# A change to a kernel

A Trainium2 kernel in raw Bass. Each change is traced through the code before it is run; then its result is given, and at the end why.

## The inputs

From the reference program:

~~~python
kernel_name = 'mk_seq_preln_d1_jaxref_r4_95ad8f'
~~~

The reference program's inputs, by name, type and shape:

~~~text
L0_attn_hidden_states: float32 [1, 2048, 512]
L0_attn_Wq: float32 [512, 512]
L0_attn_Wk: float32 [512, 512]
L0_attn_Wv: float32 [512, 512]
L0_attn_Wb: float32 [512, 8]
L0_attn_conv_q: float32 [512, 4]
L0_attn_conv_k: float32 [512, 4]
L0_attn_conv_v: float32 [512, 4]
L0_attn_norm_w: float32 [64]
L0_attn_Wo: float32 [512, 512]
L0_ffn_gate_w: float32 [16, 512]
L0_ffn_expert_up_w: float32 [16, 704, 512]
L0_ffn_expert_down_w: float32 [16, 512, 352]
L0_ffn_shared_up_w: float32 [1408, 512]
L0_ffn_shared_down_w: float32 [512, 704]
~~~

## The kernel

This version passes the check below. Parts that the changes do not touch are left out, as marked.

~~~python
from contextlib import ExitStack
import concourse.bass as bass
from concourse import mybir
F32 = mybir.dt.float32
I32 = mybir.dt.int32
ALU = mybir.AluOpType
ACT = mybir.ActivationFunctionType
AX = mybir.AxisListType
P = 128
T, D = 2048, 512
H, DH = 8, 64
NT = T // P
DC = D // P
HH = H // 2
TAPS = 4
HALO = TAPS - 1
LEVELS = 6
E = 16
LN_EPS, L2_EPS, RMS_EPS = 1e-5, 1e-6, 1e-5
I = 352
IC = [P, P, I - 2 * P]
UPW = DC * 2 * I
DNW = len(IC) * D
B = 32
# ... lines 25 to 35 left out
        self.v, self.par = v, par
def wait_tile(eng, sem, tile, per_tile=1, k=None):
    k = per_tile if k is None else k
    eng.wait_ge(sem, tile.v * per_tile + k)
def wait_before(eng, sem, tile, per_tile=1, back=1):
    if isinstance(tile.v, int) and tile.v < back:
        return
    eng.wait_ge(sem, (tile.v - (back - 1)) * per_tile)
class Chain:
    def __init__(self, eng, sem, per_tile):
        self.eng, self.sem, self.n, self.k = eng, sem, per_tile, 0
    def begin(self, tile):
        assert self.k in (0, self.n), (self.k, self.n)
        self.tile, self.k = tile, 0
        self.started = not (isinstance(tile.v, int) and tile.v == 0)
    def done(self, ins):
        ins.then_inc(self.sem, 1)
        self.k += 1
        return self.k
    def wait(self, k=None):
# ... lines 56 to 61 stand in the diff
    step(a(0), b(1), None, None)
    step(b(1), a(2), a(0), None)
    step(a(2), b(3), b(1), a(0))
    step(b(3), a(4), a(2), b(1))
    with eng.Fori(4, NT - 2, 2) as i:
        step(a(i), b(i + 1), b(i - 1), a(i - 2))
        step(b(i + 1), a(i + 2), a(i), b(i - 1))
    step(a(NT - 2), b(NT - 1), b(NT - 3), a(NT - 4))
# ... lines 70 to 76 stand in the diff
        return es.enter_context(nc.semaphore(name))
    ident = sb("ident", [P, P])
    causal = sb("causal", [P, P])
    xor_i, xor_j = sb("xor_i", [P, P], I32), sb("xor_j", [P, P], I32)
    scratch = sb("scratch", [P, 5, P])
    dist, dist_lo, dist_up, ge_a, ge_b = (scratch[:, i] for i in range(5))
    zeros = scratch[:, 0:D // P].rearrange("p c n -> p (c n)")
# ... lines 84 to 88 left out
    w3 = sb("w3", [P, 3, DC, D])
    wb = sb("wb", [P, DC, H])
    cw = sb("cw", [P, 3 * DC, TAPS])
    nw = sb("nw", [P, 1])
    wo = sb("wo", [P, DC, D])
    gw = sb("gw", [P, DC, E])
# ... lines 95 to 102 left out
    tok = sb("tok", [P, 2, D])
    sq = sb("sq", [P, 2, D])
    ss, rqk = sb("ss", [P, 2 * H]), sb("rqk", [P, 2 * H])
    qn = sb("qn", [P, D])
    kn = [sb(f"kn{i}", [P, D]) for i in range(2)]
    nkb = sb("nkb", [P, D])
    vb = [sb(f"vb{i}", [P, D]) for i in range(2)]
    QT, KT, KBT = ([sb(f"{n}{i}", [P, DC, P]) for i in range(2)] for n in ("QT", "KT", "KBT"))
    TiT, PT = ([sb(f"{n}{i}", [P, HH, P]) for i in range(2)] for n in ("TiT", "PT"))
    AB, A5 = ([sb(f"{n}{i}", [P, HH, P]) for i in range(2)] for n in ("AB", "A5"))
    A6 = [sb(f"A6_{i}", [DH, HH, DH]) for i in range(2)]
# ... lines 114 to 123 stand in the diff
    x2n = sb("x2n", [P, D])
    x2g = sb("x2g", [P, DC, P])
    x2r = [sb(f"x2r{i}", [P, D]) for i in range(2)]
    wsh = sb("wsh", [P, UPW + DNW])
    ssg, sa = sb("ssg_t", [P, len(IC), P]), sb("sa_t", [P, len(IC), P])
    def bank(name):
# ... lines 130 to 135 stand in the diff
        "shared_w_loaded", "sh_gate_psum", "sh_silu", "sh_up_psum", "sh_gated", "sh_down_psum", "sh_added"))
    s_st2 = [sem(f"acc_stored{i}") for i in range(2)]
    (s_xload, s_wload, s_wo, s_iota, s_const, s_masks, s_wos, s_S0,
     s_stats, s_r1, s_xn, s_xTp, s_xnT, s_proj, s_raw, s_conv, s_sil, s_bp, s_th, s_beta, s_nbeta,
     s_tokp, s_tok, s_sq, s_vb, s_ss, s_rqk, s_knorm, s_back, s_qkT,
     s_D1, s_AT, s_T0, s_PT, s_Y, s_Ys, s_Z, s_T, s_Rp, s_R, s_Up, s_U, s_Op, s_O, s_Sp, s_S,
     s_so, s_ro, s_on, s_oTp, s_oT, s_yp, s_x2, s_r2, s_x2n, s_x2Tp, s_x2nT, s_lgp, s_lg,
     c_dF, c_dD, c_dB, c_aF, c_init) = (sem(n) for n in (
# ... lines 144 to 166 left out
    def over_heads(ap):
        return ap.unsqueeze(2).to_broadcast([P, H, DH])
    def by_half(buf, hf):
        return buf[:, :].rearrange("p (n f d) -> p f n d", f=2, d=DH)[:, hf]
    def settle(eng):
        eng.nop(nofuse=True)
        eng.wait_ge(s_const, 5)
    def over_mats(ap):
        return ap.unsqueeze(1).to_broadcast([P, HH, P])
    def over_stack(ap):
        return ap.unsqueeze(1).to_broadcast([P, HH, B])
    with nc.Block() as block:
# ... lines 179 to 208 stand in the diff
                if old:
                    wait_tile(sp, s_hacc, old)
                    sp.dma_start(av[old.v], x2r[old.par][:, :]).then_inc(s_st2[old.par], 16)
            run_tiles(sp, step)
            for par in range(2):
                sp.wait_ge(s_st2[par], 16 * NT // 2)
        @block.gpsimd
        def _(pool):
# ... lines 217 to 250 left out
            def o_rnorm(t):
                wait_tile(pool, s_so, t)
                wait_before(pool, s_on, t)
# ... lines 254 to 258 left out
            def t64_blocks(t, hf):
# ... lines 260 to 262 left out
                for b in range(2):
                    rows = slice(B * b, B * b + B)
                    pool.tensor_copy(T64[hf][rows, :, B * b:B * b + B], Tst[hf][rows, :, :]).then_inc(s_T64, 1)
# ... lines 266 to 281 left out
        def _(act):
# ... lines 283 to 314 left out
            def back_copy(t, i):
# ... lines 316 to 318 left out
                act.activation(dst[:, :, :], mats(pF[i % 2][:, :]), ACT.Copy,
                               scale=DH ** -0.5 if i == 0 else 1.0).then_inc(s_qkT, 1)
            def ab_copy(t, hf):
# ... lines 322 to 324 left out
                for b in range(BLOCKS):
                    rows = slice(B * b, B * b + B)
                    act.activation(AB[hf][rows, :, rows], mats(pZ[hf][rows, :])[:, :, rows], ACT.Copy).then_inc(s_AB, 1)
            def a56_copy(t, hf):
                wait_before(act, s_Z, t, 2 * LEVELS)
                for b in (0, 2):
                    rows, cols = slice(B * b, B * b + B), slice(B * b + B, B * b + 2 * B)
                    act.activation(A5[hf][rows, :, cols], mats(pZ[hf][rows, :])[:, :, cols], ACT.Copy).then_inc(s_AT, 1)
                act.activation(A6[hf][:, :, :], mats(pZ[hf][0:DH, :])[:, :, DH:P], ACT.Copy).then_inc(s_AT, 1)
            def y_copy(t, k, hf):
# ... lines 335 to 341 left out
                elif k == 5:
                    for b in (1, 3):
                        rows, cols = slice(B * b, B * b + B), slice(B * (b - 1), B * b)
                        act.activation(Y5[hf][rows, :, cols], stack(pY[hf][rows, :]), ACT.Copy).then_inc(s_Ys, 1)
                else:
                    act.activation(Y6[hf][DH:P, :, :], mats(pY[hf][DH:P, :])[:, :, 0:DH], ACT.Copy)\
                       .then_inc(s_Ys, 1)
            def u_copy(t):
                wait_tile(act, s_Up, t)
                wait_before(act, s_Sp, t)
                act.activation(U[:, :, :, :], pZT[0][:, :].rearrange("p (f n d) -> p f n d", f=2, d=DH), ACT.Copy)\
# ... lines 353 to 359 stand in the diff
                    act.activation(by_half(osq, hf), o, ACT.Square).then_inc(s_O, 1)
            def oT_copy(t):
                wait_tile(act, s_oTp, t)
                wait_before(act, s_yp, t)
# ... lines 364 to 369 left out
            def keep_x2n(t):
                wait_tile(act, s_x2n, t)
                act.activation(xall[:, t.v, :], x2n[:, :], ACT.Copy).then_inc(s_xkeep, 1)
            def shared_silu(t):
                wait_tile(act, s_hg, t)
                wait_before(act, s_ha, t)
                act.activation(ssg[:, :, :], mats(pZ[0][:, 0:len(IC) * P]), ACT.Silu).then_inc(s_hs, 1)
# ... lines 377 to 420 left out
        def _(pe):
# ... lines 422 to 424 left out
                for c in range(DC):
                    mm = pe.transpose(pF[0][:, c * P:(c + 1) * P], xn[:, c * P:(c + 1) * P], ident[:, :])
                mm.then_inc(s_xTp, 1)
# ... lines 428 to 433 stand in the diff
                    wait_tile(pe, s_xnT, t)
                for c in range(DC):
                    for k in range(DC):
                        mm = pe.matmul(pF[(i + 1) % 2][:, c * P:(c + 1) * P], w3[:, i, k, c * P:(c + 1) * P],
                                       xnT[:, k, :], start=(k == 0), stop=(k == DC - 1))
# ... lines 439 to 444 stand in the diff
                mm.then_inc(s_bp, 1)
            def to_tokens(t, i):
                wait_tile(pe, s_sil, t, 3, i + 1)
# ... lines 448 to 468 left out
            def gram(t, hf):
# ... lines 470 to 474 left out
                for n in range(HH):
                    rows, cols = slice(DH * hf, DH * hf + DH), slice(n * P, (n + 1) * P)
# ... lines 477 to 527 left out
            def state_out(t):
# ... lines 529 to 533 left out
                for hf in range(2):
                    rows = slice(DH * hf, DH * hf + DH)
# ... lines 536 to 547 left out
            def outputs(t, old):
# ... lines 549 to 551 left out
                for hf in range(2):
                    rows = slice(DH * hf, DH * hf + DH)
# ... lines 554 to 558 left out
                for hf in range(2):
                    rows = slice(DH * hf, DH * hf + DH)
# ... lines 561 to 565 left out
            def oT_turn(t, nxt):
                wait_tile(pe, s_on, t)
# ... lines 568 to 572 left out
                mm.then_inc(s_oTp, 1)
            def out_proj(t, nxt):
                wait_tile(pe, s_oT, t)
                if isinstance(t.v, int) and t.v == 0:
                    pe.wait_ge(s_wos, DC)
# ... lines 578 to 583 left out
                mm.then_inc(s_yp, 1)
# ... lines 585 to 599 left out
            def shared_up(t, part):
                if isinstance(t.v, int) and t.v == 0:
                    pe.wait_ge(s_wsh, 3 * 16)
                for c in range(len(IC)):
                    for k in range(DC):
                        lo = 2 * I * k + I * part + P * c
                        mm = pe.matmul(pZ[part][:, c * P:(c + 1) * P], wsh[:, lo:lo + P], x2g[:, k, :],
                                       start=(k == 0), stop=(k == DC - 1))
                mm.then_inc((s_hg, s_hu)[part], 1)
# ... lines 609 to 620 left out
            def shared_down(t, newer):
                wait_tile(pe, s_ha, t)
                if newer:
                    wait_tile(pe, s_x2nT, newer)
                for c in range(len(IC)):
# ... lines 626 to 632 stand in the diff
                if t:
                    gram(t, 0)
                    gram(t, 1)
                    stack_a(t, 0)
# ... lines 637 to 699 left out
        def _(dve):
# ... lines 701 to 709 left out
            for b in range(BLOCKS):
                rows = slice(B * b, B * b + B)
                dve.tensor_copy(dist_st[rows, :], dist_lo[rows, rows]).then_inc(c_init, 1)
                dve.tensor_copy(ident_st[rows, :], ident[rows, rows]).then_inc(c_init, 1)
# ... lines 714 to 724 left out
                    n += 1
            dve.wait_ge(c_init, n)
            dve.memset(zeros, 0.0).then_inc(s_zero, 1)
# ... lines 728 to 737 stand in the diff
                    dve.wait_ge(s_xload, 16 if t.v == 0 else 4 * 16)
                fr.wait(0)
                wait_before(dve, s_xn, t)
                settle(dve)
                a = fr.done(dve.bn_stats(st1[:, :], xall[:, t.v, :]))
                fr.wait(a)
                settle(dve)
                b = fr.done(dve.bn_aggr(mv1[:, :], st1[:, :]))
                fr.wait(b)
                wait_before(dve, s_r1, t)
                dve.tensor_scalar(ve1[:, :], mv1[:, 1:2], LN_EPS, None, ALU.add).then_inc(s_stats, 1)
# ... lines 749 to 753 left out
            def conv(t, i, half):
# ... lines 755 to 762 left out
                for j in range(TAPS - 1):
                    for c in cs:
                        fr.wait(last[c])
                        ins = dve.scalar_tensor_tensor(out=acc[:, c, :], in0=raw[:, c, j:j + P],
# ... lines 767 to 772 left out
            def betas(t):
# ... lines 774 to 778 left out
                dve.tensor_scalar(beta[:, :], th[:, :], 0.5, 0.5, ALU.mult, ALU.add).then_inc(s_beta, 1)
# ... lines 780 to 812 left out
            def update_t(t, k, hf):
# ... lines 814 to 828 left out
                elif k == 5:
                    wait_tile(dve, s_T64, t, 2 * 2, 2 * (hf + 1))
                    dve.tensor_copy(T64[hf][B:2 * B, :, 0:B], stack(pZT[hf][B:2 * B, :])).then_inc(s_T, 1)
                    for g in range(2):
                        rows = slice(DH * g, DH * g + B)
# ... lines 834 to 836 left out
                else:
                    dve.tensor_copy(TiT[hf][0:DH, :, DH:P], mats(pZT[hf][0:DH, :])[:, :, DH:P]).then_inc(s_T, 1)
# ... lines 839 to 845 left out
            def update_s(t):
# ... lines 847 to 850 left out
                dve.tensor_tensor(S[:, :], S[:, :], pZT[1][:, 0:HH * DH], ALU.add).then_inc(s_S, 1)
            def o_sums(t):
# ... lines 853 to 857 left out
                dve.tensor_scalar(so[:, :], so[:, :], 1.0 / DH, RMS_EPS, ALU.mult, ALU.add).then_inc(s_so, 1)
            def make_on(t):
                wait_tile(dve, s_ro, t)
                wait_before(dve, s_oTp, t)
                dve.tensor_tensor(heads(on[:, :]), heads(osb[:, :]), over_heads(ro[:, :]), ALU.mult).then_inc(s_on, 1)
            def make_x2(t):
                wait_tile(dve, s_yp, t)
                if not (isinstance(t.v, int) and t.v < 2):
                    dve.wait_ge(s_st2[t.par], (t.v - t.par) * 8)
                dve.tensor_tensor(x2r[t.par][:, :], xall[:, t.v, :], pF[0][:, :], ALU.add).then_inc(s_x2, 1)
# ... lines 868 to 876 left out
                dve.tensor_scalar(ve2[:, :], mv2[:, 1:2], LN_EPS, None, ALU.add).then_inc(s_x2, 1)
# ... lines 878 to 883 left out
            def shared_gated(t):
# ... lines 885 to 887 left out
                dve.tensor_tensor(sa[:, :, :], ssg[:, :, :], mats(pZ[1][:, 0:len(IC) * P]), ALU.mult).then_inc(s_ha, 1)
            def shared_add(t):
                wait_tile(dve, s_hd, t)
                dve.tensor_tensor(x2r[t.par][:, :], x2r[t.par][:, :], pF[0][:, :], ALU.add).then_inc(s_hacc, 1)
            def logits(t):
                wait_tile(dve, s_lgp, t)
                dve.tensor_copy(lg[:, t.v, :], pF[1][:, 0:E]).then_inc(s_lg, 1)
            def step(t, nxt, prev, old):
                if nxt:
# ... lines 897 to 902 stand in the diff
                if nxt:
                    make_xn(nxt)
                if prev:
# ... lines 906 to 932 left out
                    shared_add(old)
                if t:
                    update_s(t)
# ... lines 936 to 943 stand in the diff
        return es.enter_context(nc.sbuf_tensor(name, shape, dt))
    mx, sm = sb("mx", [P, NT]), sb("sm", [P, NT])
    z, sc = sb("z", [P, NT, E]), sb("sc", [P, NT, E])
    gs, grank, gsel = (sb(n, [P, NT, G]) for n in ("gs", "grank", "gsel"))
    rank, cmp_, sel = sb("rank", [P, NT, E]), sb("cmp", [P, NT, E]), sb("sel", [P, NT, E])
    before, ones = sb("before", [P, P]), sb("ones", [P, P])
    cnt, seg, inc = sb("cnt", [P, E, NT]), sb("seg", [P, E, NT]), sb("inc", [P, E, NT])
    nti = sb("nti", [P, E], I32)
    nt, one_e, tinc, posf = sb("nt", [P, E]), sb("one_e", [P, E]), sb("tinc", [P, E]), sb("posf", [P, NT, E])
    pj = sb("pj", [P, NT, K])
    qi, qc = sb("qi", [1, NQ]), sb("qc", [1, NQ, E])
    qf, q3 = sb("qf", [1, NQ]), sb("q3", [1, NQ])
    pre = es.enter_context(nc.psum_tensor("pre", [P, NT * E], F32))
    tot = es.enter_context(nc.psum_tensor("tot", [P, NT * E], F32))
    s_z, s_e, s_d, s_k, s_sel, s_cnt = (es.enter_context(nc.semaphore(n)) for n in (
# ... lines 959 to 961 left out
    with nc.Block() as block:
# ... lines 963 to 983 left out
        def _(dve):
            n = [0]
            def link(ins):
                ins.then_inc(s_d, 1)
                n[0] += 1
                dve.wait_ge(s_d, n[0])
            def ranks(dst, v, count):
                link(dve.memset(dst, 0.0))
                for j in range(count):
                    one = v[:, :, j:j + 1]
                    tmp = cmp_[:, :, 0:count]
                    ins = dve.tensor_tensor(tmp[:, :, 0:j + 1], one.to_broadcast([P, NT, j + 1]),
                                            v[:, :, 0:j + 1], ALU.is_gt)
                    if j + 1 < count:
                        ins.then_inc(s_d, 1)
                        n[0] += 1
                        ins = dve.tensor_tensor(tmp[:, :, j + 1:], one.to_broadcast([P, NT, count - 1 - j]),
# ... lines 1001 to 1004 left out
            dve.tensor_tensor(z[:, :, :], lg[:, :, :], over(mx[:, :], E), ALU.subtract).then_inc(s_z, 1)
# ... lines 1006 to 1019 left out
            dve.tensor_scalar(sel[:, :, :], rank[:, :, :], float(K), None, ALU.is_lt).then_inc(s_sel, 1)
# ... lines 1021 to 1038 left out
            link(dve.scalar_tensor_tensor(out=cnt[:, :, :], in0=nt[:, :].unsqueeze(2).to_broadcast([P, E, NT]),
                                          scalar=float(P), in1=cnt[:, :, :], op0=ALU.mult, op1=ALU.add))
            link(dve.tensor_tensor(posf[:, :, :], pre[:, :].rearrange("p (t e) -> p t e", e=E),
                                   cnt[:, :, :].rearrange("p e t -> p t e"), ALU.add))
            for j in range(K):
                link(dve.tensor_scalar(sel[:, :, :], rank[:, :, :], float(j), None, ALU.is_equal))
                link(dve.tensor_tensor(cmp_[:, :, :], sel[:, :, :], posf[:, :, :], ALU.mult))
                link(dve.tensor_reduce(pj[:, :, j], cmp_[:, :, :], AX.X, ALU.add))
                link(dve.tensor_tensor(cmp_[:, :, :], sel[:, :, :], sc[:, :, :], ALU.mult))
                link(dve.tensor_reduce(wsel[:, :, j], cmp_[:, :, :], AX.X, ALU.add))
            link(dve.tensor_copy(pos[:, :, :], pj[:, :, :]))
            dve.wait_ge(s_k, 4)
            link(dve.tensor_tensor(qc[:, :, :], qi[:, :].unsqueeze(2).to_broadcast([1, NQ, E]),
                                   tinc[0:1, :].unsqueeze(1).to_broadcast([1, NQ, E]), ALU.is_ge))
# ... lines 1053 to 1065 stand in the diff
    def sb(name, shape, dt=F32):
        return es.enter_context(nc.sbuf_tensor(name, shape, dt))
    def sem(name):
        return es.enter_context(nc.semaphore(name))
    w = sb("w", [P, NS, UPW + DNW])
    ident = sb("ident2", [P, P])
    acc = sb("acc_all", [P, NT, D])
    gath = [sb(f"gath{i}", [P, K, D]) for i in range(2)]
    xg = [sb(f"xg{i}", [P, DC, N]) for i in range(2)]
    ssg = [sb(f"ssg{i}", [P, N]) for i in range(2)]
    sa = [sb(f"sa{i}", [P, len(IC), N]) for i in range(2)]
    xs = [sb(f"xs{i}", [P, D]) for i in range(2)]
# ... lines 1078 to 1081 left out
    def bank(n):
        return es.enter_context(nc.psum_tensor(n, [P, N], F32))
# ... lines 1084 to 1086 left out
    s_w, s_accl, s_id = sem("weights_loaded"), sem("acc_loaded"), sem("ident_ready")
    s_xgp, s_xg = sem("group_turned_psum"), sem("group_turned")
    s_scat = sem("rows_scattered")
    s_xl, s_ys = [sem(f"slots_loaded{i}") for i in range(2)], [sem(f"slots_stored{i}") for i in range(2)]
    s_xTp, s_xT, s_gp, s_g, s_up, s_a, s_aTp, s_aT, s_yp, s_y = (sem(n) for n in (
        "slotsT_psum", "slotsT_ready", "gate_psum", "gate_silu", "up_psum", "gated_ready", "gatedT_psum",
        "gatedT_ready", "y_psum2", "y_ready"))
    s_sup, s_ssg, s_sa, s_sdn, s_sacc = (sem(n) for n in (
        "shared_up_psum", "shared_silu", "shared_gated", "shared_down_psum", "shared_added"))
    s_gath = [sem(f"rows_gathered{i}") for i in range(2)]
# ... lines 1097 to 1115 stand in the diff
        return isinstance(q, int) and q >= NQ - 1
    def end(q):
        return isinstance(q, int) and q == NQ
    def wait_pos(eng, s, value):
        if not (isinstance(value, int) and value <= 0):
            eng.wait_ge(s, value)
    with nc.Block() as block:
        @block.sync
        def _(sp):
            xv = xs_d.rearrange("(q p) d -> q p d", p=P)
            yv = ys_d.rearrange("(q p) d -> q p d", p=P)
            for i in range(NG):
                sp.dma_start(acc[:, TPG * i:TPG * i + TPG, :], acc_d.rearrange("(t p) d -> p t d", p=P)
                             [:, TPG * i:TPG * i + TPG, :]).then_inc(s_accl, 16)
                sp.wait_ge(s_accl, 16 * (i + 1))
            sp.wait_ge(s_scat, 16 * NT * K)
            for q in range(2):
                sp.dma_start(xs[q][:, :], xv[q]).then_inc(s_xl[q], 16)
            def body(q, par):
                if not (isinstance(q, int) and q >= NQ - 2):
                    sp.wait_ge(s_xTp, q + 1)
                    sp.dma_start(xs[par][:, :], xv[q + 2]).then_inc(s_xl[par], 16)
                if not first(q):
                    sp.wait_ge(s_y, q)
                    sp.dma_start(yv[q - 1], y[1 - par][:, :]).then_inc(s_ys[1 - par], 16)
            run_slots(sp, body)
            ov = out.rearrange("b (t p) d -> p (b t) d", p=P)
            for i in range(0, NT, 2):
                sp.wait_ge(s_comb, i + 2)
                sp.dma_start(ov[:, i:i + 2, :], acc[:, i:i + 2, :]).then_inc(s_out, 16)
# ... lines 1146 to 1183 stand in the diff
                for j in range(K):
                    pool.indirect_dma_start(out=gath[i % 2][:, j, :], out_offset=None, in_=ys_d[:, :],
                                            in_offset=bass.IndirectOffsetOnAxis(ap=pos[:, i, j:j + 1], axis=0))\
                        .then_inc(s_gath[i % 2], 16)
        @block.scalar
        def _(act):
            def shared(groups):
                for gr in groups:
                    for i in range(TPG):
                        act.wait_ge(s_xgp, TPG * gr + i + 1)
                        if gr >= 2:
                            act.wait_ge(s_sup, len(IC) * (gr - 1))
                        act.activation(xg[gr % 2][:, :, P * i:P * i + P],
                                       pD[i][:, :].rearrange("p (c n) -> p c n", c=DC), ACT.Copy).then_inc(s_xg, 1)
                    for c in range(len(IC)):
                        u, m = len(IC) * gr + c, IC[c]
                        wait_pos(act, s_sa, u - 1)
                        act.wait_ge(s_sup, u + 1)
                        act.activation(ssg[u % 2][0:m, :], pG[u % 2][0:m, :], ACT.Silu).then_inc(s_ssg, 1)
# ... lines 1203 to 1207 left out
            def body(q, par):
                if first(q):
                    turned_rows(0, 0)
                if not first(q):
                    act.wait_ge(s_aTp, q)
                    wait_pos(act, s_yp, q - 1)
                    act.activation(aT[:, 0:2, :], pA[:, 0:2 * P].rearrange("p (c n) -> p c n", c=2), ACT.Copy)\
                       .then_inc(s_aT, 1)
                    act.activation(aT[0:IC[2], 2, :], pA[0:IC[2], 2 * P:3 * P], ACT.Copy).then_inc(s_aT, 1)
                if not last(q):
                    turned_rows(q + 1, 1 - par)
                if not end(q):
                    act.wait_ge(s_gp, q + 1)
                    wait_pos(act, s_a, q)
                    act.activation(g[:, :], pG[0][:, 0:I], ACT.Silu).then_inc(s_g, 1)
                if not first(q):
                    act.wait_ge(s_yp, q)
                    if not (isinstance(q, int) and q < 3):
                        act.wait_ge(s_ys[1 - par], (q - 1 - (1 - par)) * 8)
                    act.activation(y[1 - par][:, :], pYq[:, :], ACT.Copy).then_inc(s_y, 1)
# ... lines 1228 to 1231 left out
        def _(dve):
            comb = [0]
            def gated(gr, c):
                u, m = len(IC) * gr + c, IC[c]
                if c == 0:
                    wait_pos(dve, s_sdn, TPG * (gr - 1))
# ... lines 1238 to 1240 left out
            def accumulate(gr, i):
                j = TPG * gr + i
                dve.wait_ge(s_sdn, j + 1)
                dve.wait_ge(s_accl, 16 * (gr + 1))
                dve.tensor_tensor(acc[:, j, :], acc[:, j, :], pD[i][:, :], ALU.add).then_inc(s_sacc, 1)
            def combine(i):
                dve.wait_ge(s_gath[i % 2], 16 * K * (i // 2 + 1))
                dve.wait_ge(s_sacc, i + 1)
                for j in range(K):
                    ins = dve.scalar_tensor_tensor(out=acc[:, i, :], in0=gath[i % 2][:, j, :],
# ... lines 1251 to 1258 left out
            def shared(groups):
                combined = 0
                for gr in groups:
                    for c in range(len(IC)):
                        gated(gr, c)
                        if groups is tail:
                            combine(combined)
                            combined += 1
                for gr in groups:
                    for i in range(TPG):
                        accumulate(gr, i)
                        if groups is tail:
                            combine(combined)
                            combined += 1
                if groups is tail:
                    for i in range(combined, NT):
                        combine(i)
            def body(q, par):
                if not end(q):
                    dve.wait_ge(s_g, q + 1)
                    dve.wait_ge(s_up, q + 1)
                    wait_pos(dve, s_aTp, q)
                    dve.tensor_tensor(a[:, :], g[:, :], pU[0][:, 0:I], ALU.mult).then_inc(s_a, 1)
            shared(front)
            run_slots(dve, body)
# ... lines 1284 to 1290 stand in the diff
                        if gr == tail[0]:
                            pe.wait_ge(s_sacc, DNF)
                        for c in range(DC):
                            mm = pe.transpose(pD[i][:, c * P:(c + 1) * P], xall[:, TPG * gr + i, c * P:(c + 1) * P],
                                              ident[:, :])
                        mm.then_inc(s_xgp, 1)
                def up(gr):
                    pe.wait_ge(s_xg, TPG * (gr + 1))
                    for c in range(3):
                        u, m = 3 * gr + c, IC[c]
# ... lines 1301 to 1307 stand in the diff
                    pe.wait_ge(s_sa, 3 * (gr + 1))
                    for i in range(TPG):
                        pe.wait_ge(s_xg, TPG * groups[-1] + i + 1)
                        wait_pos(pe, s_sacc, TPG * (gr - 1) + i + 1)
# ... lines 1312 to 1318 stand in the diff
                    up(gr)
                for gr in groups:
                    down(gr)
            def turn_rows(q, par):
                pe.wait_ge(s_xl[par], (q - par) * 8 + 16)
                wait_pos(pe, s_xT, q)
                for c in range(DC):
                    mm = pe.transpose(pX[:, c * P:(c + 1) * P], xs[par][:, c * P:(c + 1) * P], ident[:, :])
                mm.then_inc(s_xTp, 1)
            def body(q, par):
                if first(q):
                    turn_rows(0, 0)
                if not end(q):
                    slot = pe.value_load(qslot[0:1, bass.ds(q, 1)], min_val=0, max_val=NS - 1)
                    expert = pe.value_load(qexp[0:1, bass.ds(q, 1)], min_val=0, max_val=E - 1)
                if not first(q):
                    before = pe.value_load(qslot[0:1, bass.ds(q - 1, 1)], min_val=0, max_val=NS - 1)
                    down = w[:, bass.ds(before, 1), :]
                    pe.wait_ge(s_a, q)
                    wait_pos(pe, s_aT, 2 * (q - 1))
                    for c in range(3):
                        mm = pe.transpose(pA[0:IC[c], c * P:(c + 1) * P], a[:, P * c:P * c + IC[c]], ident[:, :])
                    mm.then_inc(s_aTp, 1)
                if not last(q):
# ... lines 1343 to 1349 stand in the diff
                                       start=(k == 0), stop=(k == DC - 1))
                    mm.then_inc(s_gp, 1)
                if not first(q):
                    pe.wait_ge(s_aT, 2 * q)
                    wait_pos(pe, s_y, q - 1)
                    for c in range(3):
                        m = IC[c]
                        mm = pe.matmul(pYq[:, :], aT[0:m, c, :], down[0:m, :, UPW + D * c:UPW + D * (c + 1)],
                                       start=(c == 0), stop=(c == 2))
                    mm.then_inc(s_yp, 1)
                if not end(q):
                    wait_pos(pe, s_a, q)
                    for k in range(DC):
                        mm = pe.matmul(pU[0][:, 0:I], xsT[par][:, k, :],
# ... lines 1364 to 1377 stand in the diff
        lg = es.enter_context(nc.sbuf_tensor("lg", [P, NT, E], F32))
        wsel = es.enter_context(nc.sbuf_tensor("wsel", [P, NT, K], F32))
        pos = es.enter_context(nc.sbuf_tensor("pos", [P, NT, K], I32))
        qslot = es.enter_context(nc.sbuf_tensor("qslot", [1, NQ], I32))
# ... lines 1382 to 1395 stand in the diff
    import numpy as np
    import concourse.bacc as bacc
    from concourse.bass_utils import run_bass_kernel_spmd
    nc = bacc.Bacc("TRN2", target_bir_lowering=False, num_devices=1)
    laid = {n: np.asarray(inputs[n]) for n in _INS}
    laid['gate_T'] = np.asarray(inputs['L0_ffn_gate_w']).T
    up, down = np.asarray(inputs['L0_ffn_expert_up_w']), np.asarray(inputs['L0_ffn_expert_down_w'])
    sup, sdown = np.asarray(inputs['L0_ffn_shared_up_w']), np.asarray(inputs['L0_ffn_shared_down_w'])
    halves = sup.reshape(2, 2, I, D).transpose(1, 0, 2, 3).reshape(2, 2 * I, D)
    laid['up_T'] = np.concatenate([up, halves]).transpose(0, 2, 1)
    laid['down_T'] = np.concatenate([down.transpose(0, 2, 1), sdown.T.reshape(2, I, D)])
# ... lines 1407 to 1415 left out
~~~

## The check

Each version is built for the chip and then run in the instruction-level simulator with its race detector on. The run must end, and the outputs must be finite and agree with the reference within bounds. A version can fail by a data race, a semaphore race, a deadlock, NaN or inf, wrong values, a read of memory that it has not written, or a refusal by the build. The simulator fills memory that was never written with NaN and refuses most reads of bytes that still belong to an earlier tile.

## Change 1, to the kernel above

~~~diff
--- before.py
+++ after.py
@@ -56,6 +56,12 @@
         k = self.k if k is None else k
         if k or self.started:
             self.eng.wait_ge(self.sem, self.tile.v * self.n + k)
+def load_expert(eng, buf, up, down, loaded):
+    eng.dma_start(buf[:, 0:UPW].rearrange("p (c n) -> p c n", c=DC),
+                  up.rearrange("(c p) n -> p c n", p=P)).then_inc(loaded, 16)
+    eng.dma_start(buf[:, UPW:UPW + 2 * D].rearrange("p (c n) -> p c n", c=2),
+                  down[0:2 * P, :].rearrange("(c p) n -> p c n", p=P)).then_inc(loaded, 16)
+    eng.dma_start(buf[0:IC[2], UPW + 2 * D:UPW + DNW], down[2 * P:I, :]).then_inc(loaded, 16)
 def run_tiles(eng, step):
     a, b = (lambda v: Tile(v, 0)), (lambda v: Tile(v, 1))
     step(None, a(0), None, None)
@@ -70,7 +76,8 @@
     step(b(NT - 1), None, a(NT - 2), b(NT - 3))
     step(None, None, b(NT - 1), a(NT - 2))
     step(None, None, None, b(NT - 1))
-def attention(nc, es, x_d, wq_d, wk_d, wv_d, wb_d, cq_d, ck_d, cv_d, nw_d, wo_d, gw_d, wup_d, wdn_d, xall, lg, acc_d, xs_d):
+def attention(nc, es, x_d, wq_d, wk_d, wv_d, wb_d, cq_d, ck_d, cv_d, nw_d, wo_d, gw_d, wup_d, wdn_d, xall, lg, acc_d, xs_d,
+              wsh1, s_wsh1):
     def sb(name, shape, dt=F32):
         return es.enter_context(nc.sbuf_tensor(name, shape, dt))
     def sem(name):
@@ -114,10 +121,11 @@
     Tst, Yst, ZTs = ([sb(f"{n}{i}", [P, HH, B]) for i in range(2)] for n in ("Tst", "Yst", "ZTs"))
     Y5 = [sb(f"Y5_{i}", [P, HH, P]) for i in range(2)]
     Y6 = [sb(f"Y6_{i}", [P, HH, DH]) for i in range(2)]
-    T64 = [sb(f"T64_{i}", [DH, HH, DH]) for i in range(2)]
+    T64 = [buf[0:DH] for buf in Y6]
     S = sb("S", [P, HH * DH])
     R, U = sb("R", [P, 2, HH, DH]), sb("U", [P, 2, HH, DH])
-    osb, osq, on = sb("osb", [P, D]), sb("osq", [P, D]), sb("on", [P, D])
+    osb, osq = sb("osb", [P, D]), sb("osq", [P, D])
+    on = osb
     so, ro = sb("so", [P, H]), sb("ro", [P, H])
     oT = sb("oT", [P, DC, P])
     st2, mv2, r2, ve2 = sb("st2", [P, 6]), sb("mv2", [P, 2]), sb("r2", [P, 1]), sb("ve2", [P, 1])
@@ -130,6 +138,7 @@
         return es.enter_context(nc.psum_tensor(name, [P, D], F32))
     pY, pZ, pZT = ([bank(f"{n}{i}") for i in range(2)] for n in ("pY", "pZ", "pZT"))
     pF = [bank(f"pF{i}") for i in range(2)]
+    s_proj_w = [sem(f"proj_w_loaded{i}") for i in range(3)]
     s_AB, s_st, s_T64, s_clear = sem("AB_ready"), sem("A_stack_psum"), sem("T64_ready"), sem("cleared")
     s_zero, s_zeroed, s_xkeep = sem("zeros_ready"), sem("slots_zeroed"), sem("x2n_kept")
     s_wsh, s_hg, s_hs, s_hu, s_ha, s_hd, s_hacc = (sem(n) for n in (
@@ -179,30 +188,26 @@
         @block.sync
         def _(sp):
             xv = x_d.rearrange("b (t p) d -> p (b t) d", p=P)
-            for g in range(4):
-                sp.dma_start(xall[:, 4 * g:4 * g + 4, :], xv[:, 4 * g:4 * g + 4, :]).then_inc(s_xload, 16)
-                if g == 0:
-                    for i, w in enumerate((wq_d, wk_d, wv_d)):
-                        sp.dma_start(w3[:, i], w.rearrange("(c p) n -> p c n", p=P)).then_inc(s_wload, 16)
-                    sp.dma_start(wb[:, :, :], wb_d.rearrange("(c p) n -> p c n", p=P)).then_inc(s_wload, 16)
-                    for i, w in enumerate((cq_d, ck_d, cv_d)):
-                        sp.dma_start(cw[:, DC * i:DC * i + DC, :], w.rearrange("(c p) n -> p c n", p=P))\
-                          .then_inc(s_wload, 16)
+            sp.dma_start(xall[:, 0:1, :], xv[:, 0:1, :]).then_inc(s_xload, 16)
+            for i, w in enumerate((wq_d, wk_d, wv_d)):
+                sp.dma_start(w3[:, i], w.rearrange("(c p) n -> p c n", p=P)).then_inc(s_proj_w[i], 16)
+            sp.dma_start(wb[:, :, :], wb_d.rearrange("(c p) n -> p c n", p=P)).then_inc(s_wload, 16)
+            for i, w in enumerate((cq_d, ck_d, cv_d)):
+                sp.dma_start(cw[:, DC * i:DC * i + DC, :], w.rearrange("(c p) n -> p c n", p=P)).then_inc(s_wload, 16)
+            for lo, hi in ((1, 4), (4, 8), (8, NT)):
+                sp.dma_start(xall[:, lo:hi, :], xv[:, lo:hi, :]).then_inc(s_xload, 16)
             for i in range(2):
                 sp.dma_start(nw[DH * i:DH * i + DH, :], nw_d.rearrange("(p o) -> p o", o=1)).then_inc(s_wo, 16)
             sp.dma_start(wo[:, :, :], wo_d.rearrange("(c p) n -> p c n", p=P)).then_inc(s_wo, 16)
             sp.dma_start(gw[:, :, :], gw_d.rearrange("(c p) n -> p c n", p=P)).then_inc(s_wo, 16)
-            sp.dma_start(wsh[:, 0:UPW].rearrange("p (c n) -> p c n", c=DC),
-                         wup_d[E].rearrange("(c p) n -> p c n", p=P)).then_inc(s_wsh, 16)
-            sp.dma_start(wsh[:, UPW:UPW + 2 * D].rearrange("p (c n) -> p c n", c=2),
-                         wdn_d[E, 0:2 * P, :].rearrange("(c p) n -> p c n", p=P)).then_inc(s_wsh, 16)
-            sp.dma_start(wsh[0:IC[2], UPW + 2 * D:UPW + DNW], wdn_d[E, 2 * P:I, :]).then_inc(s_wsh, 16)
+            load_expert(sp, wsh, wup_d[E], wdn_d[E], s_wsh)
+            load_expert(sp, wsh1, wup_d[E + 1], wdn_d[E + 1], s_wsh1)
             rows = xs_d.rearrange("(p r) d -> p r d", p=P)
-            R4 = rows.shape[1] // 4
+            R4 = -(-rows.shape[1] // 4)
             sp.wait_ge(s_zero, 1)
             for i in range(4):
-                sp.dma_start(rows[:, R4 * i:R4 * (i + 1), :], zeros.unsqueeze(1).to_broadcast([P, R4, D]))\
-                  .then_inc(s_zeroed, 16)
+                part = rows[:, R4 * i:min(R4 * (i + 1), rows.shape[1]), :]
+                sp.dma_start(part, zeros.unsqueeze(1).to_broadcast([P, part.shape[1], D])).then_inc(s_zeroed, 16)
             sp.wait_ge(s_zeroed, 16 * 4)
             av = acc_d.rearrange("(t p) d -> t p d", p=P)
             def step(t, nxt, prev, old):
@@ -353,7 +358,7 @@
                    .then_inc(s_U, 1)
             def o_copy(t):
                 wait_tile(act, s_Op, t)
-                wait_before(act, s_on, t)
+                wait_before(act, s_oTp, t)
                 for hf in range(2):
                     o = heads(pZ[hf][:, 0:HH * DH])
                     act.activation(by_half(osb, hf), o, ACT.Copy).then_inc(s_O, 1)
@@ -428,6 +433,8 @@
             def project(t, i):
                 if i == 0:
                     wait_tile(pe, s_xnT, t)
+                if isinstance(t.v, int) and t.v == 0:
+                    pe.wait_ge(s_proj_w[i], 16)
                 if i == 2:
                     wait_tile(pe, s_raw, t, 3, 1)
                 if i == 1:
@@ -439,6 +446,8 @@
                 mm.then_inc(s_proj, 1)
             def betas(t):
                 wait_tile(pe, s_raw, t, 3, 2)
+                if isinstance(t.v, int) and t.v == 0:
+                    pe.wait_ge(s_wload, 4 * 16)
                 for k in range(DC):
                     mm = pe.matmul(in_turn(pF[0][:, 0:P], H), xnT[:, k, :], repeated(wb[:, k, :], P // H),
                                    start=(k == 0), stop=(k == DC - 1))
@@ -626,7 +635,6 @@
                     mm = pe.matmul(pF[0][:, :], sa[0:IC[c], c, :], wsh[0:IC[c], UPW + D * c:UPW + D * (c + 1)],
                                    start=(c == 0), stop=(c == len(IC) - 1))
                 mm.then_inc(s_hd, 1)
-            pe.wait_ge(s_wload, 7 * 16)
             pe.wait_ge(s_const, 5)
             pe.wait_ge(s_clear, 2 * 4)
             def step(t, nxt, prev, old):
@@ -728,10 +736,7 @@
             for buf in (AB, A5, Y5, T64):
                 for hf in range(2):
                     dve.memset(buf[hf][:, :, :], 0.0).then_inc(s_clear, 1)
-            dve.wait_ge(s_wload, 7 * 16)
-            dve.wait_ge(s_wo, 4 * 16)
-            for c in range(DC):
-                dve.tensor_scalar(wo[:, c, :], wo[:, c, :], nw[:, 0:1], None, ALU.mult).then_inc(s_wos, 1)
+            dve.wait_ge(s_wload, 4 * 16)
             def ln1_stats(t):
                 fr.begin(t)
                 if isinstance(t.v, int) and t.v < 2:
@@ -897,6 +902,10 @@
                     ln1_stats(nxt)
                 if prev:
                     o_sums(prev)
+                if t and isinstance(t.v, int) and t.v == 0:
+                    dve.wait_ge(s_wo, 4 * 16)
+                    for c in range(DC):
+                        dve.tensor_scalar(wo[:, c, :], wo[:, c, :], nw[:, 0:1], None, ALU.mult).then_inc(s_wos, 1)
                 if t:
                     start_t(t, 0)
                     start_t(t, 1)
@@ -936,8 +945,8 @@
             run_tiles(dve, step)
 G, TOPG, K = 4, 2, 4
 NE = E + 2
-NQ = 80
-assert NQ == K * T // P + E
+NQ = K * T // P + E - 1
+assert NQ % 2 == 1
 NS = 3
 def routing(nc, es, lg, wsel, pos, qslot, qexp, tiles_to):
     def sb(name, shape, dt=F32):
@@ -1053,13 +1062,12 @@
             link(dve.tensor_reduce(qf[:, :], qc[:, :, :], AX.X, ALU.add))
             link(dve.tensor_scalar(qf[:, :], qf[:, :], float(E - 1), None, ALU.min))
             link(dve.tensor_copy(qexp[:, :], qf[:, :]))
-            link(dve.tensor_scalar(qf[:, :], qf[:, :], 1.0, None, ALU.add))
             link(dve.tensor_copy(q3[:, :], qf[:, :]))
-            for m in range(NS, NE, NS):
+            for m in range(NS, E, NS):
                 link(dve.tensor_scalar(qc[:, :, 0], qf[:, :], float(m), -float(NS), ALU.is_ge, ALU.mult))
                 link(dve.tensor_tensor(q3[:, :], q3[:, :], qc[:, :, 0], ALU.add))
             link(dve.tensor_copy(qslot[:, :], q3[:, :]))
-def experts(nc, es, wup_d, wdn_d, xs_d, ys_d, acc_d, xall, wsel, pos, qslot, qexp, tiles_to, out):
+def experts(nc, es, wup_d, wdn_d, xs_d, ys_d, acc_d, xall, wsel, pos, qslot, qexp, tiles_to, wsh1, s_wsh1, out):
     N = 512
     NG = T // N
     TPG = N // P
@@ -1097,19 +1105,20 @@
     s_comb, s_cch, s_out = sem("combined"), sem("combine_chain"), sem("out_stored")
     front, tail = range(0, NG // 2), range(NG // 2, NG)
     DNF = TPG * NG // 2
-    def wup(slot, k):
-        return w[:, slot, 2 * I * k:2 * I * (k + 1)]
-    def wdn(slot, c):
-        return w[:, slot, UPW + D * c:UPW + D * (c + 1)]
+    def wup(k):
+        return wsh1[:, 2 * I * k:2 * I * (k + 1)]
+    def wdn(c):
+        return wsh1[:, UPW + D * c:UPW + D * (c + 1)]
     def run_slots(eng, body):
         body(0, 0)
         body(1, 1)
-        with eng.Fori(1, NQ // 2 - 1) as pair:
+        with eng.Fori(1, (NQ - 3) // 2) as pair:
             body(2 * pair, 0)
             body(2 * pair + 1, 1)
-        body(NQ - 2, 0)
-        body(NQ - 1, 1)
-        body(NQ, 0)
+        body(NQ - 3, 0)
+        body(NQ - 2, 1)
+        body(NQ - 1, 0)
+        body(NQ, 1)
     def first(q):
         return isinstance(q, int) and q == 0
     def last(q):
@@ -1146,38 +1155,27 @@
             sp.wait_ge(s_out, 16 * NT // 2)
         @block.gpsimd
         def _(pool):
-            def load(s, expert):
-                b = s % NS
-                pool.dma_start(w[:, b, 0:UPW].rearrange("p (c n) -> p c n", c=DC),
-                               wup_d[expert].rearrange("(c p) n -> p c n", p=P)).then_inc(s_w, 16)
-                pool.dma_start(w[:, b, UPW:UPW + 2 * D].rearrange("p (c n) -> p c n", c=2),
-                               wdn_d[expert, 0:2 * P, :].rearrange("(c p) n -> p c n", p=P)).then_inc(s_w, 16)
-                pool.dma_start(w[0:IC[2], b, UPW + 2 * D:UPW + DNW], wdn_d[expert, 2 * P:I, :]).then_inc(s_w, 16)
-            load(0, E + 1)
             pool.memset(ident[:, :], 0.0).then_inc(s_id, 1)
             pool.wait_ge(s_id, 1)
             pool.affine_select(out=ident[:, :], in_=ident[:, :], compare_op=ALU.not_equal, fill=1.0,
                                base=0, pattern=[[-1, P]], channel_multiplier=1).then_inc(s_id, 1)
+            load_expert(pool, w[:, 0], wup_d[0], wdn_d[0], s_w)
             for i in range(NT):
                 for j in range(K):
                     pool.indirect_dma_start(out=xs_d[:, :], out_offset=bass.IndirectOffsetOnAxis(
                         ap=pos[:, i, j:j + 1], axis=0), in_=xall[:, i, :], in_offset=None).then_inc(s_scat, 16)
-                if i in (1, 3):
-                    s = (i + 1) // 2
-                    pool.wait_ge(s_w, 48 * s)
-                    load(s, s - 1)
-            for s in range(NS, NE):
+            for s in range(1, E):
                 pool.wait_ge(s_w, 48 * s)
-                if s == NS:
-                    pool.wait_ge(s_sdn, DNF)
-                else:
-                    done = pool.value_load(tiles_to[0:1, s - NS - 1:s - NS], min_val=1, max_val=NQ)
-                    pool.wait_ge(s_yp, done)
-                    pool.nop(nofuse=True)
-                    pool.wait_ge(s_id, 2)
-                load(s, s - 1 if s <= E else E + 1)
+                if s < NS:
+                    load_expert(pool, w[:, s], wup_d[s], wdn_d[s], s_w)
+                    continue
+                done = pool.value_load(tiles_to[0:1, s - NS:s - NS + 1], min_val=1, max_val=NQ)
+                pool.wait_ge(s_yp, done)
+                pool.nop(nofuse=True)
+                pool.wait_ge(s_id, 2)
+                load_expert(pool, w[:, s % NS], wup_d[s], wdn_d[s], s_w)
             for par in range(2):
-                pool.wait_ge(s_ys[par], 16 * NQ // 2)
+                pool.wait_ge(s_ys[par], 16 * ((NQ + 1 - par) // 2))
             for i in range(NT):
                 if i >= 2:
                     pool.wait_ge(s_comb, i - 1)
@@ -1284,7 +1282,7 @@
             shared(tail)
         @block.tensor
         def _(pe):
-            def shared(groups, slot):
+            def shared(groups):
                 def turn(gr):
                     for i in range(TPG):
                         wait_pos(pe, s_xg, TPG * (gr - 1) + i + 1)
@@ -1301,7 +1299,7 @@
                         wait_pos(pe, s_sa, u - 1)
                         for p, off in ((pG[u % 2], 0), (pU[u % 2], I)):
                             for k in range(DC):
-                                mm = pe.matmul(p[0:m, :], wup(slot, k)[:, off + P * c:off + P * c + m],
+                                mm = pe.matmul(p[0:m, :], wup(k)[:, off + P * c:off + P * c + m],
                                                xg[gr % 2][:, k, :], start=(k == 0), stop=(k == DC - 1))
                         mm.then_inc(s_sup, 1)
                 def down(gr):
@@ -1312,7 +1310,7 @@
                         for c in range(3):
                             m = IC[c]
                             mm = pe.matmul(pD[i][:, :], sa[gr % 2][0:m, c, P * i:P * i + P],
-                                           wdn(slot, c)[0:m, :], start=(c == 0), stop=(c == 2))
+                                           wdn(c)[0:m, :], start=(c == 0), stop=(c == 2))
                         mm.then_inc(s_sdn, 1)
                 for gr in groups:
                     turn(gr)
@@ -1343,7 +1341,7 @@
                     turn_rows(q + 1, 1 - par)
                 if not end(q):
                     pe.wait_ge(s_xT, q + 1)
-                    pe.wait_ge(s_w, expert * 48 + 96)
+                    pe.wait_ge(s_w, expert * 48 + 48)
                     wait_pos(pe, s_g, q)
                     for k in range(DC):
                         mm = pe.matmul(pG[0][:, 0:I], xsT[par][:, k, :], w[:, bass.ds(slot, 1), 2 * I * k:2 * I * k + I],
@@ -1364,14 +1362,13 @@
                                        w[:, bass.ds(slot, 1), 2 * I * k + I:2 * I * (k + 1)],
                                        start=(k == 0), stop=(k == DC - 1))
                     mm.then_inc(s_up, 1)
-            pe.wait_ge(s_w, 48)
+            pe.wait_ge(s_wsh1, 48)
             pe.wait_ge(s_id, 2)
-            shared(front, 0)
+            shared(front)
             pe.wait_ge(s_sacc, DNF)
             run_slots(pe, body)
-            pe.wait_ge(s_w, 48 * NE)
             pe.wait_ge(s_y, NQ)
-            shared(tail, (NE - 1) % NS)
+            shared(tail)
 def program(nc, x, wq, wk, wv, wb, cq, ck, cv, nw, wo, gw, wup, wdn, out):
     with ExitStack() as es:
         xall = es.enter_context(nc.sbuf_tensor("xall", [P, NT, D], F32))
@@ -1382,14 +1379,16 @@
         qexp = es.enter_context(nc.sbuf_tensor("qexp", [1, NQ], I32))
         tiles_to = es.enter_context(nc.sbuf_tensor("tiles_to", [1, E], I32))
         xs_d = nc.dram_tensor("slot_rows", (NQ * P, D), F32, kind="Internal").ap()
+        wsh1 = es.enter_context(nc.sbuf_tensor("wsh1", [P, UPW + DNW], F32))
+        s_wsh1 = es.enter_context(nc.semaphore("shared_w1_loaded"))
         acc_d = nc.dram_tensor("partial_sums", (T, D), F32, kind="Internal").ap()
         ys_d = nc.dram_tensor("slot_results", (NQ * P, D), F32, kind="Internal").ap()
         with ExitStack() as inner:
-            attention(nc, inner, x, wq, wk, wv, wb, cq, ck, cv, nw, wo, gw, wup, wdn, xall, lg, acc_d, xs_d)
+            attention(nc, inner, x, wq, wk, wv, wb, cq, ck, cv, nw, wo, gw, wup, wdn, xall, lg, acc_d, xs_d, wsh1, s_wsh1)
         with ExitStack() as inner:
             routing(nc, inner, lg, wsel, pos, qslot, qexp, tiles_to)
         with ExitStack() as inner:
-            experts(nc, inner, wup, wdn, xs_d, ys_d, acc_d, xall, wsel, pos, qslot, qexp, tiles_to, out)
+            experts(nc, inner, wup, wdn, xs_d, ys_d, acc_d, xall, wsel, pos, qslot, qexp, tiles_to, wsh1, s_wsh1, out)
 _INS = ['L0_attn_hidden_states', 'L0_attn_Wq', 'L0_attn_Wk', 'L0_attn_Wv', 'L0_attn_Wb', 'L0_attn_conv_q',
         'L0_attn_conv_k', 'L0_attn_conv_v', 'L0_attn_norm_w', 'L0_attn_Wo']
 def kernel(**inputs):
~~~

### Trace

1. Hunks in order.
   - `load_expert`: three DMAs, +48 on a semaphore. `attention` gains `wsh1, s_wsh1`.
   - `T64` becomes `Y6[..][0:DH]`, and `on = osb`.
   - `s_proj_w[0..2]` added. SP loads x as tiles 0, 1-3, 4-7, 8-15, and w3 on `s_proj_w`; both shared halves are loaded; the zeroing uses a ceiling `R4`.
   - `o_copy` waits `s_oTp` instead of `s_on`.
   - PE: `project` waits `s_proj_w[i]`, `betas` waits `s_wload` 64, the initial 112 wait goes. DVE: `s_wload` 64, and the `wo` scaling moves into step t=0.
   - `NQ` 80 to 79; routing drops the +1 and its `m` loop ends at E.
   - Experts: shared weights come from `wsh1`, `run_slots` has a new tail, the Pool loads are renumbered, PE waits `expert*48+48`.

2. `T64` alias. `Y6` is [128, 4, 64], so rows 0-63 have exactly the old T64 shape, and start partition 0 is unchanged. `y_copy` writes `Y6[hf][DH:P]`, rows 64-127. Could a reader of Y6 take rows 0-63? The old clear list was `(AB, A5, Y5, T64)`, without Y6, and the printed writer fills only the upper half. In the passing version a read of the lower half would have been a read of memory that it has not written, unless an omitted line wrote it. The two names therefore use disjoint partitions. `s_clear` still reaches 4 x 2 = 8, as PE expects.

3. `on = osb`. `make_on(t)` reads and writes identical elements in one DVE op, with no offset overlap. It waits `s_ro`, which sits behind `s_so` and `s_O`. Next writer: `o_copy(t+1)` waits `s_oTp` >= t+1, the transposes of tiles 0..t. Those waited `s_on`, so PE's reads and DVE's write are both past. `osq` is covered too, since `s_on` of a tile follows its `s_so`.

4. Can the later wait in `o_copy` close a cycle? `s_oTp(t-1)` needs `s_on(t-1)`, which needs `s_ro(t-1)`, from `s_so(t-1)`, from `s_O(t-1)`: all from the previous tile. In step t DVE begins with `o_sums(prev)`, while `outputs(t, old)` belongs to tile t. The exact place of `o_copy` in ACT's step is left out. No printed wait makes the transposes of t-1 depend on `s_O(t)`, so nothing printed forms a cycle.

5. Weight loads. `s_wload` now gets wb plus three conv weights = 64; both waiters ask 64. w3: `project(0,i)` waits its own semaphore for 16, for each i. Does another engine read `cw` under the removed 112 wait? DVE waits 64 before `ln1_stats(0)`, and all tile work starts from `xn(0)`, made by DVE after that. Every reader of `cw` and `wb` is downstream.

6. `wo`: four DMAs on `s_wo` (nw twice, wo, gw) = 64. DVE waits 64, scales four chunks, `s_wos` = 4, in `step(a(0), b(1), None, None)`. `out_proj(0)` waits DC = 4 and its output comes later, with `gw` read after it. SP issues these four before its `s_zero` wait, so DVE cannot be stuck there.

7. x chunks: `ln1_stats` waits 16 for t=0 and 64 for t=1. Chunk 0 holds tile 0; all four sum to 64. The Trainium skill's DMA page warns that DMAs in flight on one semaphore can fill an early count. Here chunk 1 is queued behind seven weight DMAs, where chunk 1 of the old order stood too. The 16 wait has the same sharers as in the version that passes.

8. NQ = 64 + 16 - 1 = 79. Enough? If all 16 experts have nonzero remainders, these sum to a multiple of 128, at least 128, so full tiles <= 63 and the total <= 79. If one remainder is zero the total is at most 64 + 15. `rows.shape[1]` = 79, `R4` = 20: parts 20, 20, 20, 19 cover it, and `s_zeroed` = 64.

9. `run_slots`: q = 0, 1, then pairs 1..37 give 2..75, then 76, 77, 78, 79 with parities 0, 1, 0, 1. SP loads q+2 unless q >= 77: q=75 loads 77, q=76 loads 78, the last. Act at q=79, par=1 writes `y[0]` for tile 78 and waits (79-1-0)*8 = 624 = 39 stores, the even tiles 0..76. Final stores: 40 even, 39 odd. Pool waits 16*40 = 640 and 16*(79//2) = 624. All agree. The last `qslot` index is 78 < 79.

10. Slots. `q3` = qf less 3 for each m in 3, 6, 9, 12, 15 not above it, so expert mod 3; expert 15 gives 0. Pool loads expert s into `s % NS`. Load s=3 replaces expert 0 and waits `s_yp >= tiles_to[0]`; s=15 replaces expert 12 and reads `tiles_to[12]`. The old form for expert s-1 read `tiles_to[s-4]`, the expert three before it: the same relation. PE waits expert*48+48: expert 0 at 48, expert 15 at 768 = 16 loads. Each further load waits 48*s, so batches never mix. No cycle: expert e's load needs only tiles of expert e-3 and earlier.

11. Shared weights: `wsh1` is filled from `wup_d[E+1]`, `wdn_d[E+1]` during attention, and PE waits `s_wsh1` 48 before `shared(front)`. Column offsets match: up to 2816, down from 2816 in 512s, last chunk rows 0-95 written and `m`=96 read. The dropped wait on `s_sdn` guarded slot 0 while it held shared weights; it now holds expert 0 from the start. The dropped `48 * NE` wait is replaced by `wsh1` being long resident. `pe.wait_ge(s_y, NQ)` stays and reaches 79.

12. Space. `wsh1` adds 4352 x 4 = 17408 bytes; attention gives back 2048 (T64) and 2048 (on), net 13312. Printed attention buffers, the outer ones and `wsh1` come to roughly 190 KB, against about 212,800 usable. The omitted ones (xn, xnT, raw, conv output) cannot be totalled; about 22 KB is left for them. In experts: w 52224, acc 32768, xall 32768, gath and xg 32768, sa 12288, wsh1 17408, and smaller ones, about 203 KB. Neither shows an overflow, though attention is tight.

13. Weighing. No count, parity or slot mapping disagrees. The riskiest new access is ACT's overwrite of `osb` while PE may still transpose `on`; `wait_before(act, s_oTp, t)` closes it. Remaining doubts are the attention space total and the unseen order of `o_copy`. The forecast is that the version passes.

Verdict before the run: it passes the check (chance of passing: 87 in 100).

### Result

The version passed the check.

## Why change 1 passed

A near version produced NaN or inf:

~~~text
NonfiniteError: slot_rows has 3072 nan elements, 4.6875%
~~~

From that version to this one:

~~~diff
--- before.py
+++ after.py
@@ -204,9 +204,9 @@
             load_expert(sp, wsh1, wup_d[E + 1], wdn_d[E + 1], s_wsh1)
             rows = xs_d.rearrange("(p r) d -> p r d", p=P)
-            R4 = rows.shape[1] // 4
+            R4 = -(-rows.shape[1] // 4)
             sp.wait_ge(s_zero, 1)
             for i in range(4):
-                sp.dma_start(rows[:, R4 * i:R4 * (i + 1), :], zeros.unsqueeze(1).to_broadcast([P, R4, D]))\
-                  .then_inc(s_zeroed, 16)
+                part = rows[:, R4 * i:min(R4 * (i + 1), rows.shape[1]), :]
+                sp.dma_start(part, zeros.unsqueeze(1).to_broadcast([P, part.shape[1], D])).then_inc(s_zeroed, 16)
             sp.wait_ge(s_zeroed, 16 * 4)
             av = acc_d.rearrange("(t p) d -> t p d", p=P)
@@ -1138,7 +1138,4 @@
                              [:, TPG * i:TPG * i + TPG, :]).then_inc(s_accl, 16)
                 sp.wait_ge(s_accl, 16 * (i + 1))
-            for s in range(NS):
-                load_expert(sp, w[:, s], wup_d[s], wdn_d[s], s_w)
-                sp.wait_ge(s_w, 48 * (s + 1))
             sp.wait_ge(s_scat, 16 * NT * K)
             for q in range(2):
@@ -1163,10 +1160,14 @@
             pool.affine_select(out=ident[:, :], in_=ident[:, :], compare_op=ALU.not_equal, fill=1.0,
                                base=0, pattern=[[-1, P]], channel_multiplier=1).then_inc(s_id, 1)
+            load_expert(pool, w[:, 0], wup_d[0], wdn_d[0], s_w)
             for i in range(NT):
                 for j in range(K):
                     pool.indirect_dma_start(out=xs_d[:, :], out_offset=bass.IndirectOffsetOnAxis(
                         ap=pos[:, i, j:j + 1], axis=0), in_=xall[:, i, :], in_offset=None).then_inc(s_scat, 16)
-            for s in range(NS, E):
+            for s in range(1, E):
                 pool.wait_ge(s_w, 48 * s)
+                if s < NS:
+                    load_expert(pool, w[:, s], wup_d[s], wdn_d[s], s_w)
+                    continue
                 done = pool.value_load(tiles_to[0:1, s - NS:s - NS + 1], min_val=1, max_val=NQ)
                 pool.wait_ge(s_yp, done)
~~~

The tightest place is the zeroing of `xs_d`. `NQ` falls from 80 to 79, and `rows` gives each partition 79 rows. The scatter fills T*K = 8192 of 10112 rows, so 1920 padding rows hold only what the zeroing wrote, yet the SP loads `xv[q]` and `xv[q + 2]` read whole tiles.

With `R4 = rows.shape[1] // 4`, `R4` is 19 and four parts cover 76 rows. Rows 76 to 78 of each group of 79, 384 in all, stay unwritten. Where one is padding, a tile load meets the simulator's NaN.

The message fits. 3072 elements at 4.6875% means a view of 65536 = 128 x 512, one tile, with 3072 / 512 = 6 whole rows. A tile can hold two such groups of three, for instance rows 155 to 157 and 234 to 236. Which tile it was is not named. At 80 rows, `// 4` gave exactly 20, so the old line was complete.

Here `R4 = -(-rows.shape[1] // 4)` is 20, and `min(R4 * (i + 1), rows.shape[1])` makes the parts 20, 20, 20, 19. `s_zeroed` still reaches 64. The other lines that differ move the weight loads of experts 0 to 2 from SP to Pool; they write `w`, not `slot_rows`.

The rule is the check's: the simulator fills memory never written with NaN. The near version on a chip was not run.

The trace in hindsight. Step 8 decided it: it recounted `NQ` as 79 and the parts as 20, 20, 20, 19. It did not say what a missing row would do, and step 13 named the `osb` overwrite as the riskiest access instead.

One detail of step 4 is false: the DVE step does not begin with `o_sums(prev)`, since `ln1_stats(nxt)` is printed before it. The step's conclusion does not rest on that. 

Steps 2, 3, 4 and 12 rested partly on left-out lines: readers of `Y6`, the link from `s_ro` back to `s_O`, the place of `o_copy` in the ACT step, and the unprinted buffers. The pass settles the space doubt for the build, and the aliases and `o_copy` for the simulator and its race detector. The `s_xload` wait of step 7 raised no report there.

To carry over. When a row or tile count changes, recompute every division that splits the buffer, here 79 into 4 parts, and check that padding rows which are loaded but never scattered to are still all initialised.
